# A change to a kernel

A Trainium2 kernel in raw Bass. Each change is traced through the code before it is run; then its result is given, and at the end why.

## The inputs

From the reference program:

~~~python
kernel_name = 'mk_gnn_preln_d2_gnn_r64_84ae25'
~~~

The reference program's inputs, by name, type and shape:

~~~text
x: float32 [50000, 128]
src: int32 [12500]
dst: int32 [12500]
edge_type_16: int32 [12500]
edge_type_5: int32 [12500]
L0_gnn_Ws: float32 [5, 128, 128]
L0_gnn_bs: float32 [5, 128]
L1_gnn_weight1: float32 [8, 128, 128]
L1_gnn_comp1: float32 [16, 8]
L1_gnn_root1: float32 [128, 128]
L1_gnn_bias1: float32 [128]
L1_gnn_ln1_g: float32 [128]
L1_gnn_ln1_b: float32 [128]
L1_gnn_weight2: float32 [8, 128, 128]
L1_gnn_comp2: float32 [16, 8]
L1_gnn_root2: float32 [128, 128]
L1_gnn_bias2: float32 [128]
L1_gnn_ln2_g: float32 [128]
L1_gnn_ln2_b: float32 [128]
~~~

## The kernel

This version passes the check below. Parts that the changes do not touch are left out, as marked.

~~~python
from contextlib import ExitStack
import concourse.bass as bass
from concourse import mybir
ALU = mybir.AluOpType
ACT = mybir.ActivationFunctionType
AX = mybir.AxisListType
F32 = mybir.dt.float32
BF16 = mybir.dt.bfloat16
I32 = mybir.dt.int32
N = 50000
E = 12500
D = 128
R1 = 16
B1 = 8
HEAD = 32
P = 125
TG = 4
NT = E // P
# ... lines 19 to 26 stand in the diff
NS = 4
NQ = 3
NX = 4
SRC_, DST_, OUT_ = 0, 1, 2
def gnn_kernel(nc, x, src, dst_ext, dst_both, et_both, et5, w0, b0, v1, comp1, root1, bias1, g1, be1,
               v2, comp2, root2, bias2, g2, be2, out):
    ctx = ExitStack()
    with ctx:
        def sb(name, shape, dt=F32):
            return ctx.enter_context(nc.sbuf_tensor(name, shape, dt))
        def sem(name):
            return ctx.enter_context(nc.semaphore(name))
        def dram(name, shape, dt=F32):
# ... lines 40 to 61 stand in the diff
        wt = sb("wt", [128, 2, 9, 128])
        wsum = sb("wsum", [128, 18])
# ... lines 64 to 69 left out
        bpart = sb("bpart", [96, 2, 128], BF16)
        bias = sb("bias", [96, 2, TG, 128], BF16)
# ... lines 72 to 102 stand in the diff
        coef = sb("coef", [P, NT, R1])
        coef3 = sb("coef3", [P, NT, 48], BF16)
# ... lines 105 to 117 left out
        nowidx = sb("nowidx", [P, 2, 2 * TG], I32)
        nowout = sb("nowout", [P, TG], I32)
# ... lines 120 to 139 left out
        mv_y = sb("mv_y", [P, TG, 6])
        mv_t = sb("mv_t", [P, TG, 6])
# ... lines 142 to 149 stand in the diff
        ld_cnt = [sem("ld_cnt0"), sem("ld_cnt1")]
        pool_const, dve_const = sem("pool_const"), sem("dve_const")
        prep = sem("prep")
        w_ready = sem("w_ready")
# ... lines 154 to 166 stand in the diff
        d_sq, d_sd1, d_rs1, d_yn = sem("d_sq"), sem("d_sd1"), sem("d_rs1"), sem("d_yn")
        d_ynT, d_t, d_z = sem("d_ynT"), sem("d_t"), sem("d_z")
# ... lines 169 to 171 left out
        now_ready = sem("now_ready")
        g_s = [sem("g_s0"), sem("g_s1")]
# ... lines 174 to 177 left out
        s_norm = [sem("s_norm0"), sem("s_norm1")]
        t_x1 = [sem("t_x10"), sem("t_x11")]
# ... lines 180 to 193 left out
        out_now = sem("out_now")
# ... lines 195 to 216 left out
        def is_last(i):
            return type(i) is int and i == NG - 1
        def reuse(eng, s, n):
            if type(n) is not int or n > 0:
                eng.wait_ge(s, n)
        def counted(eng, reg):
            eng.reg_add(reg, reg, 1)
            return eng.snap(reg)
        def column(ap, i):
            return ap[:, i, :] if type(i) is int else ap[:, bass.ds(i, 1), :].squeeze(1)
# ... lines 227 to 250 left out
        def ahead2(i, k, q):
            return None if type(i) is int and i > NG - 3 else (i + 2, k + 1, q)
        def message_group(kind, i, k, q, l):
            return ahead2(i, k, q) if l and kind == "N" else ahead(i, k, q)
        turn_bank = [E1, D1]
        def uses(q):
            return (NG + 1) // 2 if q == 0 else NG // 2
        def merged(*streams):
            at = [((j + 0.5) / len(s), n, x) for n, s in enumerate(streams) for j, x in enumerate(s)]
            return [x for _, _, x in sorted(at, key=lambda a: a[:2])]
        def stream(kind, n, sub=0):
# ... lines 262 to 272 stand in the diff
        THIRD = dict(Z=0, Y=1, X=2)
        START = stream("X", 7, 0) + merged(stream("Y", 6), stream("X", 7, 1))
# ... lines 275 to 277 left out
        def _(sp):
            sp.dma_start(raw[:, SRC_, :], src.rearrange("(t p) -> t p", p=P)).then_inc(ld_idx, 16)
            sp.dma_start(raw[:, DST_, :], dst_ext[1:1 + E].rearrange("(t p) -> t p", p=P)).then_inc(ld_idx, 16)
            sp.dma_start(raw[:, OUT_, :], dst_ext[2:2 + E].rearrange("(t p) -> t p", p=P)).then_inc(ld_idx, 16)
            def load_x(n, r):
                sp.dma_start(xin[:, r, :, :], dense_rows(x, n)).then_inc(d_x[r], 16)
            def store_out(item):
                n, _, par, _, r = item
# ... lines 286 to 294 left out
            for l, (b, g, be, comp) in enumerate(((bias1, g1, be1, comp1), (bias2, g2, be2, comp2))):
# ... lines 296 to 299 left out
                sp.wait_ge(dve_const, 1)
                sp.dma_start(take[96:96 + R1, 2 + BLK + l * B1:2 + BLK + (l + 1) * B1], comp).then_inc(ld_w, 16)
# ... lines 302 to 305 left out
            def load_count(i, q):
                for h, p0 in ((0, 0), (1, 32), (0, 64)):
                    sp.dma_start(dstb[p0:p0 + 32, q, :],
                                 dst_both[h, bass.ds(i * GE, GE + 1)].partition_broadcast(32)).then_inc(ld_cnt[q], 16)
                for h, p0 in ((0, 0), (1, 32), (0, 96)):
                    sp.dma_start(et5b[p0:p0 + 32, q, :],
                                 et_both[h, bass.ds(i * GE, GE)].partition_broadcast(32)).then_inc(ld_cnt[q], 16)
# ... lines 313 to 318 stand in the diff
                    reuse(sp, cnt_hot, i)
                    load_count(i + 1, 1 - q)
                ((last, _, _),) = steps_p(i, k, q, four)
                store_out(last)
            each_four(sp, pass_p, 4, 1)
            def load_edges(i, q):
                sp.dma_start(dstb[:, q, :], dst_ext[bass.ds(i * GE, GE + 1)].partition_broadcast(128)).then_inc(ld_e[q], 16)
                sp.dma_start(et5b[:, q, :], et5[bass.ds(i * GE, GE)].partition_broadcast(128)).then_inc(ld_e[q], 16)
# ... lines 327 to 329 left out
            def store_sources(i, k, q):
                sp.wait_ge(s_norm[q], k + 1)
                sp.dma_start(rows_of(tab1, E, i), ne[:, :, :]).then_inc(st_ns, 16)
            store_sources(0, 0, 0)
            def pass_a(i, k, q):
                (last, _, _), (last1, _, _) = steps_a(i, k, q)
                if type(i) is not int or i < NG - 2:
                    sp.wait_ge(dve_const, 1)
# ... lines 338 to 341 left out
                sp.wait_ge(t_x1[q], k + 1)
# ... lines 343 to 357 left out
            def pass_b(i, k, q, four):
# ... lines 359 to 364 left out
                sp.wait_ge(dve_const, 1)
# ... lines 366 to 375 left out
            def pass_c(i, k, q):
                if not is_last(i):
                    sp.wait_ge(dve_const, 1)
# ... lines 379 to 384 left out
        def _(pool):
            pool_reg = pool.alloc_register("pool_reg")
# ... lines 387 to 402 stand in the diff
            nc.gpsimd.affine_select(out=anti_t[:, :], in_=anti_t[:, :], compare_op=ALU.not_equal, fill=1.0,
                                    base=-(NT - 1), pattern=[[1, NT]], channel_multiplier=1)
            nc.gpsimd.affine_select(out=anti[:, :], in_=anti[:, :], compare_op=ALU.not_equal, fill=1.0,
                                    base=-(P - 1), pattern=[[1, 128]], channel_multiplier=1).then_inc(pool_const, 1)
            for m in range(3):
                if m:
                    pool.wait_ge(pool_const, m + 1)
                nc.gpsimd.affine_select(out=sel[:, :, :], in_=sel[:, :, :], compare_op=ALU.not_equal, fill=1.0,
                                        base=-R1 * m, pattern=[[-1, R1], [0, 128]], channel_multiplier=1
                                        ).then_inc(pool_const, 1)
            pool.wait_ge(pool_const, 4)
# ... lines 414 to 501 stand in the diff
                        in_offset=bass.IndirectOffsetOnAxis(ap=nowidx[:, q, j:j + 1], axis=0),
                    ).then_inc(g_s[q], 16)
            pool.wait_ge(st_ns, 16 * NG)
            pool.wait_ge(st_nt, 16 * NG)
            pool.wait_ge(t_x1[0], uses(0))
            pool.wait_ge(t_x1[1], uses(1))
            gather_m(tab1, 0, 0, 0, 0)
            gather_m(tab1, 1, 0, 1, 0)
            def pass_b(i, k, q, four):
                for x_ in ORDER_B:
                    if x_[0] == "I" and ahead2(i, k, q):
                        gather_m(tab1, *ahead2(i, k, q), 0)
# ... lines 514 to 516 left out
            def scatter(i, q):
# ... lines 518 to 524 stand in the diff
                for j in range(TG):
                    pool.indirect_dma_start(
                        out=out, out_offset=bass.IndirectOffsetOnAxis(ap=nowout[:, j:j + 1], axis=0),
                        in_=x1b[:, q, j, :], in_offset=None, bounds_check=N - 1, oob_is_err=False,
# ... lines 529 to 540 left out
        def _(act):
# ... lines 542 to 559 left out
            def bring(dst, src_, ready, n, done, func):
                act.wait_ge(ready, n)
                nc.scalar.activation(dst, src_, func).then_inc(done, 1)
# ... lines 563 to 566 left out
            def dense(x_, steps):
# ... lines 568 to 571 left out
                n, _, _, _, r = item
# ... lines 573 to 609 left out
            def pass_a(i, k, q):
                n = i + 1
                for x_ in ORDER_A:
                    kind, j, _ = x_
# ... lines 614 to 617 left out
                    elif (kind, j) == ("G", 0):
                        squares(E1, sq_e, mv_y, s_y, n, s_sq, s_sd1)
# ... lines 620 to 623 left out
                        normalize(ne2, x1e, mv_t, t_rs, n, t_norm)
# ... lines 625 to 634 stand in the diff
                              coef_turned, n, coef_ready, ACT.Copy)
# ... lines 636 to 639 left out
            def messages(x_, group, l):
                if group is None:
# ... lines 642 to 676 left out
        def _(pe):
            pe_reg = pe.alloc_register("pe_reg")
# ... lines 679 to 686 stand in the diff
                for j in range(TG):
# ... lines 688 to 731 left out
            for n_, x_ in enumerate(START):
# ... lines 733 to 757 stand in the diff
                        for t_ in range(TG):
                            t = nc.tensor.matmul(E1[0:P, t_ * 32:t_ * 32 + 2 + BLK + R1],
# ... lines 760 to 771 stand in the diff
                i, k, q = group
                n = i + 1
                if j == 4:
                    pe.wait_ge(s_norm[q], k + 1)
                    reuse(pe, s_yn, i)
                    turn_rows(E1, ne).then_inc(s_hT, 1)
                elif j == 6:
                    pe.wait_ge(s_h, n)
                    reuse(pe, t_mean, i)
                    nc.tensor.matmul(E2[:, 0:GE], w0t[:, :], fe[:, 0, :], start=True, stop=True).then_inc(s_m0, 1)
                    rows_out(E1, fe[:, 0, :], 0).then_inc(s_y, 1)
                elif j == 8:
                    pe.wait_ge(agg_ready, n)
                    turn_back(E2, agg[:, 0, :]).then_inc(agg_T, 1)
            for j in range(9):
                edges(j, (0, 0, 0))
            def pass_a(i, k, q):
                n = i + 1
                for x_ in ORDER_A:
                    kind, j, _ = x_
# ... lines 792 to 795 left out
                    elif (kind, j) == ("G", 6):
# ... lines 797 to 825 stand in the diff
                        t.then_inc(coef_turned, 1)
            each_group(pe, pass_a)
            def messages(x_, group, l):
                if group is None:
# ... lines 830 to 832 left out
                if x_[0] == "N":
                    if j == 0:
                        pe.wait_ge(g_s[q], (k + 1 + (1 + l) * uses(q)) * 64)
# ... lines 836 to 840 left out
                elif j < B1 + NQ:
                    b = j - NQ
                    if b == 0:
                        pe.wait_ge(dve_const, 1)
# ... lines 845 to 852 left out
            def edge_rows(x_, i, k, q, l):
# ... lines 854 to 859 left out
                elif j == 2:
                    pe.wait_ge(m_sum, n)
                    turn_back(E2, total).then_inc(m_y, 1)
                elif j == 5:
                    pe.wait_ge(m_yn, n)
                    turn_rows(E2, ye).then_inc(m_ynT, 1)
                elif j == 8 and l:
                    pe.wait_ge(m_z, n)
                    turn_back(E2, fo).then_inc(m_back, 1)
            def two_halves(order, l):
# ... lines 870 to 883 left out
                    each_group(pe, one, 3)
# ... lines 885 to 891 stand in the diff
            two_halves(ORDER_C, 1)
        @block.vector
        def _(dve):
            v = nc.vector
            steps = [0]
            def own_step(ins):
                steps[0] += 1
                ins.then_inc(prep, 1)
                dve.wait_ge(prep, steps[0])
            for t in (ident, identb, anti):
# ... lines 902 to 909 stand in the diff
            v.memset(carryc[:, :], 0.0)
            v.memset(runs[0:64, :], 0.0)
            v.memset(runs[64:128, :], 1.0)
            for r in range(4):
                v.memset(blockno[r * HEAD:(r + 1) * HEAD, :], float(r))
            v.memset(carry[:, :], 0.0).then_inc(dve_const, 1)
            dve.wait_ge(dve_const, 2)
# ... lines 917 to 944 stand in the diff
            def moments(rows, st, mv, var):
                taken = counted(dve, stats_reg)
# ... lines 947 to 949 left out
                dve.wait_ge(dve_const, 1)
# ... lines 951 to 962 left out
            def scale_rows(dst, b, mv, done):
                v.tensor_tensor(dst[:, :, :], rows4(b), mv[:, :, INV:INV + 1].to_broadcast([P, TG, D]),
                                ALU.mult).then_inc(done, 1)
            def leaky(dst, t_, ready, n, done):
                dve.wait_ge(ready, n)
                v.scalar_tensor_tensor(dst, t_, SLOPE, t_, ALU.mult, ALU.max).then_inc(done, 1)
            def dense(x_, steps_):
# ... lines 970 to 990 left out
                elif (kind, j) == ("Z", 6):
                    dve.wait_ge(d_back, n)
                    reuse(dve, d_st[par], h * 16)
                    v.tensor_tensor(outr[:, par, :, :], xin[:, r, :, :], rows4(D3), ALU.add).then_inc(d_out, 1)
# ... lines 995 to 1006 left out
            own_step(v.tensor_tensor(brow[:, :, :], brow[:, :, :], bsum[:, :].unsqueeze(2).to_broadcast([128, 2, 128]),
                                     ALU.subtract))
            for m in range(3):
                own_step(v.tensor_copy(bpart[:, :, :], brow[0:96, :, :]))
                for l in range(2):
                    v.tensor_copy(bias[32 * m:32 * m + 1, l, :, :],
                                  bpart[32 * m:32 * m + 1, l, :].unsqueeze(1).to_broadcast([1, TG, 128]))
# ... lines 1014 to 1037 stand in the diff
                        v.tensor_tensor(contc[:, :], dstb[:, q, 1:GE + 1], dstb[:, q, 0:GE], ALU.is_equal)
                        v.tensor_scalar(hotc[:, :], et5b[:, q, :], relno[:, :], None, ALU.is_equal).then_inc(cnt_hot, 1)
                    elif (kind, j) == ("C", 1):
                        dve.wait_ge(cnt_hot, n)
                        reuse(dve, cnt_carry, i)
                        v.tensor_tensor_scan(runc[:, :], contc[:, :], hotc[:, :], carryc[:, :],
                                             ALU.mult, ALU.add).then_inc(cnt_run, 1)
                    elif (kind, j) == ("C", 2):
                        dve.wait_ge(cnt_run, n)
                        v.tensor_copy(carryc[:, :], runc[:, GE - 1:GE]).then_inc(cnt_carry, 1)
                        v.scalar_tensor_tensor(prodc[:, :], hotc[:, :], runs[:, :], runc[:, :], ALU.max, ALU.mult
                                               ).then_inc(cnt_prods, 1)
                    elif (kind, j) == ("C", 4):
# ... lines 1051 to 1060 stand in the diff
                    return
                i, k, q = group
                n = i + 1
                if j == 0:
                    dve.wait_ge(g_s[q], (k + 1) * 64)
# ... lines 1066 to 1073 left out
                elif j == 7:
# ... lines 1075 to 1080 left out
                    v.tensor_tensor_scan(agg[:, 0, :], grp(cont, i, GE), msg[:, :], carry[:, 2:3],
                                         ALU.mult, ALU.add).then_inc(agg_ready, 1)
                elif j == 8:
                    dve.wait_ge(agg_ready, n)
# ... lines 1085 to 1104 stand in the diff
                if m < 2:
                    own_step(v.tensor_tensor(coef[:, :, :], coef[:, :, :], coef3[:, :, m * R1:(m + 1) * R1],
                                             ALU.subtract))
            for j in range(3, 9):
                edges(j, (0, 0, 0))
            def pass_a(i, k, q):
                n = i + 1
                for x_ in ORDER_A:
                    kind, j, _ = x_
# ... lines 1114 to 1124 left out
                    elif (kind, j) == ("G", 1):
# ... lines 1126 to 1128 left out
                        v.tensor_tensor(x1e[:, :, :], gat[:, q, TG:2 * TG, :], mean[:, :, :], ALU.add
                                        ).then_inc(t_x1[q], 1)
                        inverse(mv_y, s_sd1, n, s_rs1)
                        reuse(dve, st_zs, 16 * i)
                        scale_rows(ye, E1, mv_y, s_yn)
                    elif (kind, j) == ("G", 2):
                        dve.wait_ge(t_x1[q], k + 1)
# ... lines 1136 to 1162 stand in the diff
            def messages(x_, group, l):
                if group is None:
# ... lines 1165 to 1167 left out
                if x_[0] == "N":
# ... lines 1169 to 1179 left out
                elif j == B1 + NQ:
                    dve.wait_ge(m_mm, (m + 1) * B1)
                    reuse(dve, carried, m + NG)
                    v.tensor_tensor_scan(agg[:, q, :], grp(cont, i, GE), E1[:, 0:GE], carry[:, l:l + 1],
                                         ALU.mult, ALU.add).then_inc(m_agg, 1)
# ... lines 1185 to 1261 left out
~~~

## The check

Each version is built for the chip and then run in the instruction-level simulator with its race detector on. The run must end, and the outputs must be finite and agree with the reference within bounds. A version can fail by a data race, a semaphore race, a deadlock, NaN or inf, wrong values, a read of memory that it has not written, or a refusal by the build. The simulator fills memory that was never written with NaN and refuses most reads of bytes that still belong to an earlier tile.

## Change 1, to the kernel above

~~~diff
--- before.py
+++ after.py
@@ -19,8 +19,6 @@
 NG = NT // TG
 GE = TG * P
 NI = N // GE
-LOB = 256
-HIC = 98
 BLK = 4
 EPS = 1e-5
 SLOPE = 0.1
@@ -40,22 +38,20 @@
             return nc.dram_tensor(name, shape, dt).ap()
         tab1 = dram("tab1", [2 * E, D])
         tab2 = dram("tab2", [2 * E, D])
+        node_row = dram("node_row", [N, 1], I32)
         x1_dram = dram("x1_dram", [E, D])
         own1_dram = dram("own1_dram", [D, E])
         own2_dram = dram("own2_dram", [D, E])
         ident = sb("ident", [128, 128])
         identb = sb("identb", [128, 128], BF16)
+        no_row = sb("no_row", [P, N // P], I32)
         anti = sb("anti", [128, 128])
         anti_t = sb("anti_t", [NT, NT])
         sel = sb("sel", [48, R1, 128], BF16)
         ones = sb("ones", [128, 128])
         onesb = sb("onesb", [128, 128], BF16)
-        zerob = sb("zerob", [48, HIC], BF16)
-        iota_lo = sb("iota_lo", [P, LOB])
         relno = sb("relno", [128, 1])
         runs = sb("runs", [128, 1])
-        rowno = sb("rowno", [P, 1])
-        tileno = sb("tileno", [P, NT])
         slotno = sb("slotno", [P, NT])
         blockno = sb("blockno", [128, 1])
         epst = sb("epst", [128, 1])
@@ -72,31 +68,24 @@
         take = sb("take", [128, 2 + BLK + 2 * B1])
         raw = sb("raw", [NT, 3, P], I32)
         rawf = sb("rawf", [NT, 3, P])
-        part = sb("part", [NT, 4, P], I32)
-        turn = sb("turn", [NT, 7, P])
+        turn = sb("turn", [NT, 3, P])
         lastf = sb("lastf", [NT, P])
         gidx = sb("gidx", [P, NG, 2 * TG], I32)
         sidx = sb("sidx", [P, NG, TG], I32)
-        tidx = sb("tidx", [P, NG, TG], I32)
-        meta = sb("meta", [P, NG, 6 * TG])
-        metat = sb("metat", [P, 5 * TG])
-        metag = sb("metag", [P, 5 * TG])
+        tidx = sb("tidx", [P, NG, 2 * TG], I32)
         found = sb("found", [P, NT])
-        foundi = sb("foundi", [P, NT], I32)
+        nowrow = sb("nowrow", [P, 2, 2 * TG], I32)
+        nowsrc = sb("nowsrc", [P, 2, TG], I32)
+        rowsrc = sb("rowsrc", [P, 2, TG], I32)
         hit = sb("hit", [P, NT])
         slotf = sb("slotf", [P, NT])
-        res = sb("res", [P, TG])
-        hot_hi = sb("hot_hi", [P, TG, 2 * HIC], BF16)
-        hot_lo = sb("hot_lo", [P, 2, TG, LOB], BF16)
-        hot_hit = sb("hot_hit", [HIC, TG * 2, 128], BF16)
-        node_tab = sb("node_tab", [HIC, 2, 2, LOB], BF16)
-        junk = sb("junk", [P, TG, LOB], BF16)
         dstb = sb("dstb", [128, 2, GE + 1], I32)
         et5b = sb("et5b", [128, 2, GE], I32)
         scaled = sb("scaled", [128, NS, GE])
         contc, hotc, runc, prodc = (scaled[:, m, :] for m in range(4))
         carryc = sb("carryc", [128, 1])
         flip = sb("flip", [NT, P])
+        cnt_all = sb("cnt_all", [P, NT, 2 + BLK + R1])
         cnt_f = sb("cnt_f", [P, NT])
         cnt_b = sb("cnt_b", [P, NT])
         rdeg = sb("rdeg", [P, NT, BLK])
@@ -142,8 +131,6 @@
         bank = [ctx.enter_context(nc.psum_tensor(f"bank{i}", [128, 512], F32)) for i in range(8)]
         D1, D2, D3, E1, E2, E3 = bank[0:6]
         hot_bank = bank[6]
-        look_bank = [bank[6], bank[7]]
-        table_bank = lambda v, c: bank[6 + v][0:HIC, c * LOB:(c + 1) * LOB]
         coef_bank = bank[5:8]
         rows4 = lambda b: b[0:P, :].rearrange("p (t f) -> p t f", f=D)
         ld_idx, ld_w = sem("ld_idx"), sem("ld_w")
@@ -154,13 +141,12 @@
         idx_split, idx_turned, idx_ready = sem("idx_split"), sem("idx_turned"), sem("idx_ready")
         cnt_hot, cnt_run, cnt_prods, cnt_summed, cnt_saved, cnt_carry = (
             sem("cnt_hot"), sem("cnt_run"), sem("cnt_prods"), sem("cnt_summed"), sem("cnt_saved"), sem("cnt_carry"))
-        cnt_flipped, flip_saved = sem("cnt_flipped"), sem("flip_saved")
+        bwd_ready, cnt_flipped, flip_saved = sem("bwd_ready"), sem("cnt_flipped"), sem("flip_saved")
         coef_now, coef_turned, coef_ready = sem("coef_now"), sem("coef_turned"), sem("coef_ready")
-        meta_now, metag_now, tab_high, tab_hot, tab_added, tab_sum, tab_ready = (
-            sem("meta_now"), sem("metag_now"), sem("tab_high"), sem("tab_hot"), sem("tab_added"), sem("tab_sum"), sem("tab_ready"))
-        hot_ready, hot_turned, hot_saved, looked, looked_used, found_now = (
-            sem("hot_ready"), sem("hot_turned"), sem("hot_saved"), sem("looked"), sem("looked_used"), sem("found_now"))
-        slots_ready, meta_ready = sem("slots_ready"), sem("meta_ready")
+        tab_cleared, row_now, row_stored = sem("tab_cleared"), sem("row_now"), sem("row_stored")
+        src_now, found_now = sem("src_now"), sem("found_now")
+        looked = [sem("looked0"), sem("looked1")]
+        slots_ready, dests_ready = sem("slots_ready"), sem("dests_ready")
         d_x = [sem(f"d_x{r}") for r in range(NX)]
         stats, d_var, d_sd, d_rs, d_norm = (sem("stats"), sem("d_var"), sem("d_sd"), sem("d_rs"), sem("d_norm"))
         d_hT, d_h, d_y = sem("d_hT"), sem("d_h"), sem("d_y")
@@ -262,11 +248,10 @@
             return [(kind, j, sub) for j in range(n)]
         def steps_in(text):
             return [(x[0], int(x[1:].rstrip("'")), int(x[-1] == "'")) for x in text.split()]
-        ORDER_P = steps_in("C0 X0 Z0 X1 C1 Z1 C2 Y0 Z2 C3 T0 X2 Y1 T1 Y2 T2 Z3 X3 Z4 T3 Z5 Y3 Y4 X4 X5 C4 Z6 Y5 "
-                           "X6 T4")
-        ORDER_A = steps_in("G0 E0 Z0 X0 Y0 L0 X1 L1 L2 E1 Z1 Z2 Y1 X2 Y2 Z3 G1 Y3 Z4 X3 E2 Y4 L3 E3 Z5 X4 G2 "
-                           "I0 X5 Z6 Y5 X6 L4 I1 G3 E4 Z0' Z1' L5 Z2' Y0' E5 X0' L6 G4 Z3' E6 X1' Y1' G5 X2' "
-                           "Z4' X3' Y2' G6 Y3' Z5' X4' L7 E7 G7 Y4' E8 X5' Y5' Z6' X6'")
+        ORDER_P = steps_in("Z2 C0 X0 Z0 Y0 X1 Z3 C1 Z1 Y1 C2 Y2 Y3 X2 C3 Z4 Y4 Z5 C4 X3 Y5 X4 Z6 X6 X5")
+        ORDER_A = steps_in("X0 Y0 Z0 E1 Z2 E0 Y1 Y2 Z1 G0 X2 E2 Z5 X4 X1 Z4 Z3 Y5 X0' Y3 X3 Y4 E3 G1 L0 X5 X6 "
+                           "I0 X1' E4 Z2' Z0' L6 L5 Z6 Y0' G3 E6 Z5' E5 G2 Z1' Z3' X2' G4 Y2' Y1' X4' G5 X3' Z4' "
+                           "G6 E7 Y3' Z6' X6' X5' Y5' E8 L7 I1 G7 Y4'")
         ORDER_B = steps_in("X0 Z0 N0 N1 X1 Z1 U0 U1 M0 Y0 M1 Z2 U2 M2 M3 U3 Y1 M4 U4 M5 M6 I0 M7 Y2 X2 M8 Z3 X3 "
                            "U5 Y3 Z4 Y4 X4 M9 U6 M10 X5 Z5 U7 Y5 M11 Z6 X6")
         ORDER_C = steps_in("M0 M1 U0 U1 M2 M3 U2 U3 M4 U4 M5 M6 U5 M7 U6 U7 M8 U8 N0 N1 M9 U9 N2 M10 M11")
@@ -313,6 +298,7 @@
                 sp.dma_start(et5b[64:96, q, :], et5[bass.ds(i * GE, GE)].partition_broadcast(32)).then_inc(ld_cnt[q], 16)
             sp.wait_ge(pool_const, 1)
             load_count(0, 0)
+            sp.dma_start(node_row.rearrange("(p c) o -> p (c o)", p=P), no_row[:, :]).then_inc(tab_cleared, 16)
             def pass_p(i, k, q, four):
                 if not is_last(i):
                     sp.wait_ge(dve_const, 1)
@@ -387,16 +373,21 @@
             pool.reg_mov(pool_reg, 0)
             out_reg = pool.alloc_register("out_reg")
             pool.reg_mov(out_reg, 0)
+            row_reg = pool.alloc_register("row_reg")
+            pool.reg_mov(row_reg, 0)
+            used_reg = [pool.alloc_register("used0"), pool.alloc_register("used1")]
+            for reg in used_reg:
+                pool.reg_mov(reg, 0)
+            look_reg = pool.alloc_register("look_reg")
+            pool.reg_mov(look_reg, 0)
             pool.wait_ge(dve_const, 1)
             nc.gpsimd.affine_select(out=ident[:, :], in_=ident[:, :], compare_op=ALU.not_equal, fill=1.0,
                                     base=0, pattern=[[-1, 128]], channel_multiplier=1)
             nc.gpsimd.affine_select(out=identb[:, :], in_=identb[:, :], compare_op=ALU.not_equal, fill=1.0,
                                     base=0, pattern=[[-1, 128]], channel_multiplier=1)
             exact = dict(allow_small_or_imprecise_dtypes=True)
-            nc.gpsimd.iota(iota_lo[:, :], [[1, LOB]], base=0, channel_multiplier=0, **exact)
-            nc.gpsimd.iota(rowno[:, :], [[0, 1]], base=0, channel_multiplier=1, **exact)
-            nc.gpsimd.iota(tileno[:, :], [[LOB // 2, NT]], base=LOB // 2, channel_multiplier=0, **exact)
             nc.gpsimd.iota(slotno[:, :], [[P, NT]], base=E, channel_multiplier=1, **exact)
+            nc.gpsimd.iota(tidx[:, :, TG:2 * TG], [[TG * P, NG], [P, TG]], base=0, channel_multiplier=1)
             nc.gpsimd.iota(relno[:, :], [[0, 1]], base=0, channel_multiplier=1, **exact)
             nc.gpsimd.iota(dstb[:, :, :], [[0, 2], [1, GE + 1]], base=0, channel_multiplier=0)
             nc.gpsimd.memset(epst[:, :], EPS)
@@ -414,88 +405,106 @@
             nc.gpsimd.affine_select(out=take[:, 2:2 + BLK], in_=take[:, 2:2 + BLK], compare_op=ALU.not_equal,
                                     fill=1.0, base=-64, pattern=[[-1, BLK]], channel_multiplier=1
                                     ).then_inc(pool_const, 1)
-            def counter(name):
-                reg = pool.alloc_register(name)
-                pool.reg_mov(reg, 0)
-                return reg
-            def next_of(reg, by=1):
-                pool.reg_add(reg, reg, by)
-                return pool.snap(reg)
-            added_reg = counter("added")
-            meta_reg = pool.alloc_register("meta_reg")
-            pool.reg_mov(meta_reg, 0)
-            def parts_of(i):
-                copies = counted(pool, meta_reg)
-                nc.gpsimd.tensor_copy(metag[:, :], column(meta, i)[:, 0:5 * TG]).then_inc(metag_now, 1)
-                return copies
-            def now(i, q, ap, c0, n):
-                copies = counted(pool, pool_reg)
-                nc.gpsimd.tensor_copy(nowidx[:, q, c0:c0 + n], column(ap, i)).then_inc(now_ready, 1)
-                return copies
             def gather_x(i, k, q, j0):
                 for j in range(j0, j0 + TG):
                     pool.indirect_dma_start(
                         out=gat[:, q, j, :], out_offset=None, in_=x,
                         in_offset=bass.IndirectOffsetOnAxis(ap=nowidx[:, q, j:j + 1], axis=0),
                     ).then_inc((g_s if j < TG else g_d)[q], 16)
-            def gather_sources(i, k, q):
+            def next_indices(ap, i, q, n):
+                nc.gpsimd.tensor_copy(nowidx[:, q, 0:n], column(ap, i)).then_inc(now_ready, 1)
+            def next_sources(i, k, q):
+                reuse(pool, g_s[q], 64 * k)
                 reuse(pool, g_d[q], 64 * k)
                 pool.wait_ge(idx_ready, 1)
-                copies = now(i, q, gidx, 0, 2 * TG)
+                next_indices(gidx, i, q, 2 * TG)
+            def gather_sources(i, k, q):
+                copied = counted(pool, pool_reg)
+                again = type(k) is not int or k > 0
+                used = counted(pool, used_reg[q]) if again else 0
                 pool.wait_ge(idx_split, 1)
-                reuse(pool, s_norm[q], k)
-                pool.wait_ge(now_ready, copies)
+                if again:
+                    pool.wait_ge(s_norm[q], used)
+                pool.wait_ge(now_ready, copied)
                 gather_x(i, k, q, 0)
             def gather_dests(i, k, q):
+                again = type(k) is not int or k > 0
+                used = pool.snap(used_reg[q]) if again else 0
                 pool.wait_ge(idx_split, 1)
-                reuse(pool, t_x1[q], k)
+                if again:
+                    pool.wait_ge(t_x1[q], used)
                 gather_x(i, k, q, TG)
+            def next_rows(i, q):
+                if type(i) is not int or i > 1:
+                    pool.wait_ge(row_stored, 64 * (i - 1))
+                pool.wait_ge(dests_ready, 1)
+                nc.gpsimd.tensor_copy(nowrow[:, q, :], column(tidx, i)).then_inc(row_now, 1)
+            def store_rows(i, q):
+                copied = counted(pool, row_reg)
+                pool.wait_ge(tab_cleared, 16)
+                pool.wait_ge(row_now, copied)
+                for j in range(TG):
+                    pool.indirect_dma_start(
+                        out=node_row, out_offset=bass.IndirectOffsetOnAxis(ap=nowrow[:, q, j:j + 1], axis=0),
+                        in_=nowrow[:, q, TG + j:TG + j + 1], in_offset=None, bounds_check=N - 1, oob_is_err=False,
+                    ).then_inc(row_stored, 16)
+            def next_lookup(i, q):
+                if type(i) is not int or i > 1:
+                    pool.wait_ge(found_now, i - 1)
+                pool.wait_ge(idx_ready, 1)
+                nc.gpsimd.tensor_copy(nowsrc[:, q, :], column(gidx, i)[:, 0:TG]).then_inc(src_now, 1)
+            def look_up(i, q):
+                copied = counted(pool, look_reg)
+                pool.wait_ge(idx_split, 1)
+                pool.wait_ge(src_now, copied)
+                for j in range(TG):
+                    pool.indirect_dma_start(
+                        out=rowsrc[:, q, j:j + 1], out_offset=None, in_=node_row,
+                        in_offset=bass.IndirectOffsetOnAxis(ap=nowsrc[:, q, j:j + 1], axis=0),
+                    ).then_inc(looked[q], 16)
+            def save_found(i, k, q):
+                pool.wait_ge(looked[q], (k + 1) * 64)
+                nc.gpsimd.tensor_copy(found[:, bass.ds(i * TG, TG)], rowsrc[:, q, :]).then_inc(found_now, 1)
+            next_sources(0, 0, 0)
             gather_sources(0, 0, 0)
             gather_dests(0, 0, 0)
+            next_sources(1, 0, 1)
             gather_sources(1, 0, 1)
             gather_dests(1, 0, 1)
+            next_sources(2, 1, 0)
+            next_lookup(0, 0)
+            next_rows(0, 0)
             def pass_p(i, k, q, four):
-                for x_ in ORDER_P:
-                    kind, j, _ = x_
-                    if kind == "T" and j < TG:
-                        again = type(i) is not int or i > 0
-                        if j == 0:
-                            pool.wait_ge(meta_ready, 1)
-                            reuse(pool, tab_high, i * TG)
-                            there = parts_of(i)
-                        free = next_of(added_reg) if again else None
-                        pool.wait_ge(meta_ready, 1)
-                        if again:
-                            pool.wait_ge(tab_added, free)
-                        pool.wait_ge(metag_now, there)
-                        nc.gpsimd.tensor_scalar(hot_hi[:, j, :], iota_lo[:, 0:2 * HIC],
-                                                metag[:, 2 * TG + j:2 * TG + j + 1], None,
-                                                ALU.is_equal).then_inc(tab_high, 1)
+                if not is_last(i):
+                    next_rows(i + 1, 1 - q)
+                store_rows(i, q)
             each_four(pool, pass_p, 4, 1)
+            pool.wait_ge(row_stored, 16 * TG * NG)
             def pass_a(i, k, q):
                 for x_ in ORDER_A:
                     kind, j, _ = x_
                     if kind == "I" and ahead2(i, k, q):
-                        (gather_dests if j else gather_sources)(*ahead2(i, k, q))
+                        if j == 0:
+                            gather_sources(*ahead2(i, k, q))
+                        else:
+                            gather_dests(*ahead2(i, k, q))
+                            if type(i) is not int or i < NG - 3:
+                                next_sources(i + 3, k + 1 + q, 1 - q)
                     elif (kind, j) == ("L", 0):
-                        pool.wait_ge(tab_ready, 1)
-                        reuse(pool, looked_used, i)
-                        there = parts_of(i)
-                        pool.wait_ge(tab_ready, 1)
-                        pool.wait_ge(metag_now, there)
-                        for t_ in range(TG):
-                            nc.gpsimd.tensor_scalar(hot_lo[:, 0, t_, :], iota_lo[:, :],
-                                                    metag[:, TG + t_:TG + t_ + 1], None, ALU.is_equal)
-                            t = nc.gpsimd.tensor_scalar(hot_hi[:, t_, :], iota_lo[:, 0:2 * HIC],
-                                                        metag[:, t_:t_ + 1], None, ALU.is_equal)
-                        t.then_inc(hot_ready, 1)
+                        if type(i) is not int or i > 0:
+                            save_found(i - 1, k - 1 + q, 1 - q)
+                        look_up(i, q)
+                        if not is_last(i):
+                            next_lookup(i + 1, 1 - q)
             each_group(pool, pass_a, 3)
+            save_found(NG - 1, NG // 2, 0)
             def gather_m(tab, i, k, q, l):
                 reuse(pool, m_gT[q], k + (uses(q) if l else 0))
                 pool.wait_ge(slots_ready, 1)
-                copies = now(i, q, sidx, 0, TG)
+                next_indices(sidx, i, q, TG)
+                copied = counted(pool, pool_reg)
                 pool.wait_ge(idx_split, 1)
-                pool.wait_ge(now_ready, copies)
+                pool.wait_ge(now_ready, copied)
                 for j in range(TG):
                     pool.indirect_dma_start(
                         out=gat[:, q, j, :], out_offset=None, in_=tab,
@@ -518,7 +527,7 @@
                 reuse(pool, st_out, 16 * TG * i)
                 done = counted(pool, out_reg)
                 pool.wait_ge(slots_ready, 1)
-                nc.gpsimd.tensor_copy(nowout[:, :], column(tidx, i)).then_inc(out_now, 1)
+                nc.gpsimd.tensor_copy(nowout[:, :], column(tidx, i)[:, 0:TG]).then_inc(out_now, 1)
                 pool.wait_ge(slots_ready, 1)
                 pool.wait_ge(out_now, done)
                 pool.wait_ge(m_out, done)
@@ -625,10 +634,6 @@
                     elif (kind, j) == ("G", 7):
                         reuse(act, st_h, 16 * i)
                         bring(fo[:, :], E3[:, 0:GE], t_hT, n, t_h, ACT.Relu)
-                    elif (kind, j) == ("L", 2):
-                        bring(hot_hit[:, :, 0:P],
-                              hot_bank[0:HIC, :].bitcast(BF16).rearrange("p (c e) -> p c e", e=128)[:, :, 0:P],
-                              hot_turned, n, hot_saved, ACT.Copy)
                     elif (kind, j) == ("L", 7):
                         bring(grp(coeft, i, GE).rearrange("p (t e) -> p t e", e=P),
                               hot_bank[0:48, :].bitcast(BF16).rearrange("p (t e) -> p t e", e=128)[:, 0:TG, 0:P],
@@ -679,8 +684,8 @@
             pe.reg_mov(pe_reg, 0)
             pe.wait_ge(pool_const, 5)
             pe.wait_ge(idx_split, 1)
-            for m in range(7):
-                t = nc.tensor.transpose((E1, E2)[m // 4][0:P, (m % 4) * 128:(m % 4) * 128 + NT], turn[:, m, :],
+            for m in range(3):
+                t = nc.tensor.transpose(E1[0:P, m * 128:m * 128 + NT], turn[:, m, :],
                                         ident[0:NT, 0:NT])
             t.then_inc(idx_turned, 1)
             def turn_rows(b, rows):
@@ -733,25 +738,11 @@
                 if n_ == BARE:
                     pe.wait_ge(w_ready, 1)
                 dense(x_, [(None, first_items(x_), first_items(x_))] * 2)
-            def table_zero(**flags):
-                for v in range(2):
-                    t = nc.tensor.matmul(bank[6 + v][0:HIC, :], zerob[0:48, 0:HIC],
-                                         sel[:, 0:4, :].rearrange("p c e -> p (c e)"), **flags)
-                return t
-            table_zero(start=True, stop=False)
             def pass_p(i, k, q, four):
                 for x_ in ORDER_P:
                     kind, j, _ = x_
                     if kind in "XYZ":
                         dense(x_, steps_p(i, k, q, four))
-                    elif kind == "T" and j > 0:
-                        pe.wait_ge(tab_hot, i * TG + j)
-                        pe.wait_ge(tab_high, i * TG + j)
-                        for v in range(2):
-                            for c in range(2):
-                                t = nc.tensor.matmul(table_bank(v, c), hot_hi[:, j - 1, c * HIC:(c + 1) * HIC],
-                                                     hot_lo[:, v, j - 1, :], start=False, stop=False)
-                        t.then_inc(tab_added, 1)
                     elif (kind, j) == ("C", 3):
                         pe.wait_ge(cnt_prods, i + 1)
                         reuse(pe, cnt_saved, i)
@@ -760,12 +751,10 @@
                                                  prodc[:, t_ * P:(t_ + 1) * P], take[:, :], start=True, stop=True)
                         t.then_inc(cnt_summed, 1)
             each_four(pe, pass_p, 4, 1)
-            table_zero(start=False, stop=True).then_inc(tab_sum, 1)
-            pe.wait_ge(cnt_saved, NG)
+            pe.wait_ge(bwd_ready, 1)
             nc.tensor.matmul(E3[0:NT, 0:P], cnt_b[:, :], anti[0:P, 0:P], start=True, stop=True).then_inc(cnt_flipped, 1)
             pe.wait_ge(flip_saved, 1)
             nc.tensor.matmul(E3[0:P, 128:128 + NT], flip[:, :], anti_t[:, :], start=True, stop=True).then_inc(cnt_flipped, 1)
-            pe.wait_ge(tab_ready, 1)
             def edges(j, group):
                 if group is None:
                     return
@@ -797,29 +786,10 @@
                         pe.wait_ge(t_norm, n)
                         reuse(pe, t_h, i)
                         turn_rows(E3, ne2).then_inc(t_hT, 1)
-                    elif (kind, j) == ("L", 1):
-                        pe.wait_ge(hot_ready, n)
+                    elif (kind, j) == ("L", 6):
+                        pe.wait_ge(dve_const, 1)
                         reuse(pe, coef_ready, i)
-                        turned = hot_bank[0:HIC, :].bitcast(BF16).rearrange("p (c e) -> p c e", e=128)
-                        for t_ in range(TG):
-                            for c in range(2):
-                                t = nc.tensor.transpose(turned[:, 2 * t_ + c, 0:P],
-                                                        hot_hi[:, t_, c * HIC:(c + 1) * HIC], identb[0:P, 0:P])
-                        t.then_inc(hot_turned, 1)
-                    elif (kind, j) == ("L", 3):
-                        pe.wait_ge(hot_saved, n)
-                        reuse(pe, looked_used, i)
-                        for t_ in range(TG):
-                            b = look_bank[t_ // 2][0:P, (t_ % 2) * LOB:(t_ % 2 + 1) * LOB]
-                            for c in range(2):
-                                for v in range(2):
-                                    t = nc.tensor.matmul(b, hot_hit[:, 2 * t_ + c, 0:P], node_tab[:, v, c, :],
-                                                         start=(c == 0 and v == 0), stop=(c == 1 and v == 1))
-                        t.then_inc(looked, 1)
-                    elif (kind, j) == ("L", 6):
-                        copied = counted(pe, pe_reg)
-                        pe.wait_ge(dve_const, 1)
-                        pe.wait_ge(coef_now, copied)
+                        pe.wait_ge(coef_now, n)
                         turned = hot_bank[0:48, :].bitcast(BF16)
                         for t_ in range(TG):
                             t = nc.tensor.transpose(turned[:, t_ * 128:t_ * 128 + P], coef3g[:, t_, :], identb[0:P, 0:P])
@@ -885,7 +855,6 @@
                 else:
                     each_four(pe, one, 2, 7)
             pe.wait_ge(coef_ready, NG)
-            pe.wait_ge(looked_used, NG)
             pe.wait_ge(t_h, NG)
             two_halves(ORDER_B, 0)
             pe.wait_ge(m_tt, NG)
@@ -902,8 +871,8 @@
                 v.memset(t[:, :], 0.0)
             v.memset(sel[:, :, :], 0.0)
             v.memset(anti_t[:, :], 0.0)
+            v.memset(no_row[:, :], -1)
             v.memset(take[:, :], 0.0).then_inc(dve_const, 1)
-            v.memset(zerob[:, :], 0.0)
             v.memset(ones[:, :], 1.0)
             v.memset(onesb[:, :], 1.0)
             v.memset(bias[:, :, :, :], 0.0)
@@ -917,28 +886,19 @@
             v.memset(take[0:32, 0:1], 1.0)
             v.memset(take[32:64, 1:2], 1.0).then_inc(dve_const, 1)
             dve.wait_ge(ld_idx, 48)
-            v.tensor_copy(rawf[:, :, :], raw[:, :, :])
-            for m in range(2):
-                v.tensor_single_scalar(part[:, 2 * m, :], raw[:, m, :], 8, ALU.logical_shift_right)
-                own_step(v.tensor_single_scalar(part[:, 2 * m + 1, :], raw[:, m, :], LOB - 1, ALU.bitwise_and))
+            own_step(v.tensor_copy(rawf[:, :, :], raw[:, :, :]))
             v.tensor_copy(turn[:, 0:2, :], rawf[:, 0:2, :])
             own_step(v.tensor_tensor(lastf[:, :], rawf[:, DST_, :], rawf[:, OUT_, :], ALU.is_equal))
-            v.scalar_tensor_tensor(turn[:, 2, :], lastf[:, :], float(1 << 20), rawf[:, DST_, :], ALU.mult, ALU.add)
-            v.tensor_copy(turn[:, 3:7, :], part[:, :, :])
-            own_step(v.tensor_copy(rawf[:, 2, :], part[:, 2, :]))
-            v.scalar_tensor_tensor(turn[:, 5, :], lastf[:, :], 1024.0, rawf[:, 2, :],
-                                   ALU.mult, ALU.add).then_inc(idx_split, 1)
+            v.scalar_tensor_tensor(turn[:, 2, :], lastf[:, :], float(1 << 20), rawf[:, DST_, :], ALU.mult, ALU.add
+                                   ).then_inc(idx_split, 1)
             dve.wait_ge(idx_turned, 1)
-            tb = lambda m: (E1, E2)[m // 4][0:P, (m % 4) * 128:(m % 4) * 128 + NT].rearrange("p (g t) -> p g t", t=TG)
+            tb = lambda m: E1[0:P, m * 128:m * 128 + NT].rearrange("p (g t) -> p g t", t=TG)
             v.tensor_copy(gidx[:, :, 0:TG], tb(0))
             v.tensor_copy(gidx[:, :, TG:2 * TG], tb(1)).then_inc(idx_ready, 1)
-            v.tensor_copy(tidx[:, :, :], tb(2))
-            for m in range(4):
-                v.tensor_copy(meta[:, :, m * TG:(m + 1) * TG], tb(3 + m))
+            v.tensor_copy(tidx[:, :, 0:TG], tb(2)).then_inc(dests_ready, 1)
             for r in range(1, 4):
-                v.tensor_scalar(relno[32 * r:32 * r + 32, :], relno[32 * r:32 * r + 32, :], -32.0 * r, None, ALU.add)
-            v.tensor_copy(meta[:, :, 4 * TG:5 * TG], tileno[:, :].rearrange("p (g t) -> p g t", t=TG)
-                          ).then_inc(meta_ready, 1)
+                own_step(v.tensor_scalar(relno[32 * r:32 * r + 32, :], relno[32 * r:32 * r + 32, :], -32.0 * r, None,
+                                         ALU.add))
             MEAN, VAR, SHIFT, SUM, ROOT, INV = range(6)
             stats_reg = dve.alloc_register("stats_reg")
             dve.reg_mov(stats_reg, 0)
@@ -1014,24 +974,12 @@
                 own_step(v.tensor_tensor(brow[0:96, :, :], brow[0:96, :, :], bpart[:, :, :], ALU.subtract))
             v.tensor_copy(bsum[:, :], bsum[:, :]).then_inc(w_ready, 1)
             start(START[BARE:])
-            def one_hots(i, kinds):
-                v.tensor_copy(metat[:, 0:kinds * TG], column(meta, i)[:, 0:kinds * TG]).then_inc(meta_now, 1)
             def pass_p(i, k, q, four):
                 n = i + 1
                 for x_ in ORDER_P:
                     kind, j, _ = x_
                     if kind in "XYZ":
                         dense(x_, steps_p(i, k, q, four))
-                    elif kind == "T" and j < TG:
-                        if j == 0:
-                            reuse(dve, tab_hot, i * TG)
-                            one_hots(i, 5)
-                            dve.wait_ge(meta_now, n)
-                        reuse(dve, tab_added, i * TG + (j + 1 - TG))
-                        c = lambda m: metat[:, m * TG + j:m * TG + j + 1]
-                        v.tensor_scalar(hot_lo[:, 0, j, :], iota_lo[:, :], c(3), c(4), ALU.is_equal, ALU.mult)
-                        v.tensor_scalar(hot_lo[:, 1, j, :], iota_lo[:, :], c(3), rowno[:, :],
-                                        ALU.is_equal, ALU.mult).then_inc(tab_hot, 1)
                     elif (kind, j) == ("C", 0):
                         dve.wait_ge(ld_cnt[q], (k + 1) * 112)
                         reuse(dve, cnt_summed, i)
@@ -1051,10 +999,7 @@
                         dve.wait_ge(cnt_summed, n)
                         g = E1[0:P, 0:TG * 32].rearrange("p (t c) -> p t c", c=32)
                         now = bass.ds(i * TG, TG)
-                        v.tensor_copy(cnt_f[:, now], g[:, :, 0])
-                        v.tensor_copy(cnt_b[:, now], g[:, :, 1])
-                        v.tensor_copy(rdeg[:, now, :], g[:, :, 2:2 + BLK])
-                        v.tensor_copy(coef[:, now, :], g[:, :, 2 + BLK:2 + BLK + R1]).then_inc(cnt_saved, 1)
+                        v.tensor_copy(cnt_all[:, now, :], g[:, :, 0:2 + BLK + R1]).then_inc(cnt_saved, 1)
             each_four(dve, pass_p, 4, 1)
             def edges(j, group):
                 if group is None:
@@ -1085,20 +1030,17 @@
                     v.tensor_copy(carry[:, 2:3], agg[:, 0, GE - 1:GE]).then_inc(carried, 1)
             for j in range(3):
                 edges(j, (0, 0, 0))
-            dve.wait_ge(tab_sum, 1)
-            for v_ in range(2):
-                for c in range(2):
-                    t = v.tensor_copy(node_tab[:, v_, c, :], table_bank(v_, c))
-            t.then_inc(tab_ready, 1)
             dve.wait_ge(cnt_saved, NG)
-            own_step(v.tensor_scalar(rdeg[:, :, :], rdeg[:, :, :], 1.0, None, ALU.max))
+            v.tensor_copy(cnt_b[:, :], cnt_all[:, :, 1]).then_inc(bwd_ready, 1)
+            v.tensor_copy(cnt_f[:, :], cnt_all[:, :, 0])
+            own_step(v.tensor_scalar(rdeg[:, :, :], cnt_all[:, :, 2:2 + BLK], 1.0, None, ALU.max))
             own_step(v.reciprocal(rdeg[:, :, :], rdeg[:, :, :]))
             dve.wait_ge(cnt_flipped, 1)
             v.tensor_copy(flip[:, :], E3[0:NT, 0:P]).then_inc(flip_saved, 1)
             dve.wait_ge(cnt_flipped, 2)
             own_step(v.scalar_tensor_tensor(cnt_f[:, :], cnt_f[:, :], -1.0, E3[0:P, 128:128 + NT], ALU.add, ALU.add))
             own_step(v.reciprocal(cnt_b[:, :], cnt_f[:, :]))
-            own_step(v.tensor_tensor(coef[:, :, :], coef[:, :, :],
+            own_step(v.tensor_tensor(coef[:, :, :], cnt_all[:, :, 2 + BLK:2 + BLK + R1],
                                      cnt_b[:, :].unsqueeze(2).to_broadcast([P, NT, R1]), ALU.mult))
             for m in range(3):
                 own_step(v.tensor_copy(coef3[:, :, m * R1:(m + 1) * R1], coef[:, :, :]))
@@ -1136,27 +1078,13 @@
                         moments(x1e, st_t, mv_t, t_var)
                     elif (kind, j) == ("G", 4):
                         scale_and_shift(mv_t, t_sd, n, t_rs)
-                    elif (kind, j) == ("L", 4):
-                        dve.wait_ge(looked, n)
-                        for t_ in range(TG):
-                            t = v.tensor_tensor_reduce(
-                                junk[:, t_, :], look_bank[t_ // 2][0:P, (t_ % 2) * LOB:(t_ % 2 + 1) * LOB],
-                                hot_lo[:, 0, t_, :], 1.0, 0.0, ALU.mult, ALU.add, res[:, t_:t_ + 1])
-                        t.then_inc(looked_used, 1)
-                        dve.wait_ge(looked_used, n)
-                        v.tensor_copy(found[:, bass.ds(i * TG, TG)], res[:, :]).then_inc(found_now, 1)
                     elif (kind, j) == ("L", 5):
                         reuse(dve, coef_turned, i)
                         v.tensor_copy(coef3g[:, :, :], coef3[:, bass.ds(i * TG, TG), :]).then_inc(coef_now, 1)
             each_group(dve, pass_a)
             dve.wait_ge(found_now, NG)
-            own_step(v.tensor_copy(foundi[:, :], found[:, :]))
-            own_step(v.tensor_single_scalar(foundi[:, :], foundi[:, :], 7, ALU.logical_shift_right))
-            own_step(v.tensor_copy(hit[:, :], foundi[:, :]))
-            own_step(v.scalar_tensor_tensor(slotf[:, :], hit[:, :], float(P - 128), found[:, :], ALU.mult, ALU.add))
-            own_step(v.tensor_scalar(slotf[:, :], slotf[:, :], -float(P), None, ALU.add))
-            own_step(v.tensor_tensor(slotf[:, :], slotf[:, :], slotno[:, :], ALU.subtract))
-            own_step(v.tensor_scalar(hit[:, :], hit[:, :], 0.5, None, ALU.is_gt))
+            own_step(v.tensor_scalar(hit[:, :], found[:, :], -0.5, None, ALU.is_gt))
+            own_step(v.tensor_tensor(slotf[:, :], found[:, :], slotno[:, :], ALU.subtract))
             own_step(v.tensor_tensor(slotf[:, :], slotf[:, :], hit[:, :], ALU.mult))
             own_step(v.tensor_tensor(slotf[:, :], slotf[:, :], slotno[:, :], ALU.add))
             v.tensor_copy(sidx[:, :, :], slotf[:, :].rearrange("p (g t) -> p g t", t=TG)).then_inc(slots_ready, 1)
~~~

### Trace

1. The hunks in order.
   - Constants `LOB` and `HIC` go.
   - DRAM `node_row` [50000,1] I32 and SBUF `no_row` [125,400] arrive; the one-hot, meta and table buffers go. `turn` shrinks to 3 planes and `tidx` grows to [P,25,8]. `nowrow`, `nowsrc`, `rowsrc`, `cnt_all` arrive.
   - `look_bank` and `table_bank` go. Semaphores `tab_cleared`, `row_now`, `row_stored`, `src_now`, `looked[2]`, `dests_ready`, `bwd_ready` come in.
   - `ORDER_P` and `ORDER_A` are reordered.
   - SP clears `node_row`.
   - Pool gets registers, an iota into `tidx`, split index copies, scatters and lookups.
   - ACT loses L2. PE loses the table matmuls, L1, L3 and the waits `tab_ready` and `looked_used`.
   - DVE drops the splits and one-hots, merges the count copies, and shortens the slot arithmetic.

2. Values. The iota gives `tidx[p,g,4+j] = 500g+125j+p`, the edge number t*125+p. The old path decoded (t+1)*128+p to the same number: subtract 3*(t+1), then 125. A miss is now -1, tested by `found > -0.5`. The slot is `(found-slotno)*hit+slotno`, so a hit gives the edge and a miss gives E+edge. All values are far below 2^24, so fp32 is exact.

3. Can two edges scatter to one node? `turn[:,2]` adds 1<<20 where DST equals the next destination, so those indices exceed `bounds_check=N-1` and drop. With destinations grouped, as the counting by runs presumes, one writer per node remains. The repeated-index warning does not bite.

4. Table clear. `v.memset(no_row, -1)` precedes the `take` memset that increments `dve_const`. Pool waits for that before `pool_const` reaches 1, and SP waits for `pool_const` 1 before its DMA. The view is 125*400 = 50000, complete. Each `store_rows` waits `tab_cleared` 16, the full DMA count. Every entry is thus written before lookup.

5. Scatter buffers. Prologue: `next_rows(0,0)`, so `row_now`=1. Pass 0: `next_rows(1,1)` has no `row_stored` wait and takes slot 1 fresh; `store_rows(0)` waits `row_now`≥1. Pass 1: `next_rows(2,0)` waits `row_stored`≥64, exactly what was issued by then, so slot 0 is free. Pass 10: `next_rows(11,1)` waits 640 with 640 issued. Pass 24: no next; `store_rows` waits 25. After the loop 1600 = 16*4*25. No partial DMA count can satisfy any of these waits early.

6. Operands of those copies: `tidx[:, :, 0:4]` comes from DVE under `dests_ready`. The upper half comes from Pool's own iota, before the `pool_const` increments that Pool itself waits on. Each Q7 core reads its own partitions. The DVE write of the lower half follows PE's `pool_const` 5 wait through `idx_turned`.

7. Lookups. Pass 0 L0: `look_up(0,0)` waits `src_now` 1, then `next_lookup(1,1)`. Pass 1: `save_found(0,0,0)` waits `looked[0]`≥64; `look_up(1,1)`; `next_lookup(2,0)` waits `found_now`≥1. Pass 2: `save_found(1,0,1)`, `look_up(2,0)` overwrites `rowsrc[0]`, whose reader finished under `found_now`≥1. Pass 13 (k=6,q=1): `save_found(12,6,0)` waits 448 = 7*64. End: `save_found(24,12,0)` waits 832 = 13*64. DVE waits 25. `nowsrc` slots are freed by the same `looked` wait.

8. Does a register loop reach i=0 there? `type(i) is not int or i > 0` would then save group -1. The body of `each_group` is left out, so this is not closed by printed code. A pair loop with tail 3 admits either head 0 or head 2. It stays the main residual doubt.

9. Source indices. `now_ready` counts 1 (group 0), 2 (group 1), 3 (group 2) in the prologue. Then in pass i, `gather_sources(i+2)` counts to i+3 before `next_sources(i+3)` adds another. For i=5 (k=2,q=1), group 8 needs k'=4: `k+1+q`=4, and `g_s[0]`≥256 covers groups 0, 2, 4, 6, all issued. At i=21, `next_sources(24)` runs; at 22 it stops, while the gather of 24 still runs. There are 25 copies and 25 counts, so `gather_m` continues at 26. `used_reg[q]` reaches k for group k of that parity, which matches the old `s_norm[q]` and `t_x1[q]` values. The snap for destinations follows the increment in the same pass.

10. Orders. `Z2` now stands before `Z0`, and `Z5` before `Z3`. Only order within one engine's filtered list matters. On the printed parts, PE takes E4, E6, ACT G0, DVE G1 and G2, PE G6, ACT G7: all ascending. `L6 L5` is PE waiting on DVE, which has no intervening dependence on PE's L6. E4, E6 and E8 stay ascending. For X, Y and Z the engine assignments are mostly left out. The swapped pairs can all be met by a three-engine rotation, for example Z5 on PE with Z3 on ACT and Z4 on DVE. Nothing printed contradicts it. `X0'` before `X3` depends on unseen buffering.

11. Counts. `cnt_all` takes g columns 0:22 inside strides of 32, all written by the PE matmul of width 22. DVE waits `cnt_saved` 25, copies `cnt_b` with `bwd_ready`, and PE waits on that before reading it. `cnt_b` is overwritten only after `cnt_flipped`. `cnt_f` is read after later waits on the same engine. `coef` is written from `cnt_all`.

12. Removed waits. `tab_ready` on PE guarded banks 6 and 7, now free of tables. E1 reads by the count copy finish before `bwd_ready`, so the later `turn_rows(E1, ne)` is ordered. `looked_used` guarded banks 6 and 7; `coef_ready` NG still covers bank 6, and bank 7 has no printed reader. E3's flip result is read before the DVE work leading to `t_norm`. `coef_now` ≥ n equals the old counter, one per group.

13. Start-up. Three transposes fit E1: 2*128+100 = 356 columns. C3's later write of E1 waits `cnt_prods`, behind DVE's index reads. The relation-number adjustments use `own_step`, keeping `prep` counts consistent. SBUF shrinks overall.

14. Weighing: the arithmetic, double buffers and semaphore totals agree. The riskiest new access is the `node_row` gather after scatters; `pool.wait_ge(row_stored, 16 * TG * NG)` closes it. Residual risks are a deadlock or buffer clash from the reordered dense stages, then the group -1 save. The forecast is that the version passes.

Verdict before the run: it passes the check (chance of passing: 73 in 100).

### Result

The version passed the check. It also gave the right result on a Trainium2 chip.

## Why change 1 passed

A near version failed with a data race:

~~~text
RaceCondition: Single-core race (core 0)
READ(rawf) without proper synchronization with prior op WRITE(rawf) which is DVE instruction #21, but this READ is only synchronized with DVE instructions through #18.
Prior Instruction I-6299 : DVE TensorCopy wait:S[ld_idx]>=48 out=[dt.float32@rawf_set:[[375, 100], [1, 375]]] in=[dt.int32@raw_set:[[375, 100], [1, 375]]] 
Current Instruction I-6300 : DVE TensorCopy out=[dt.float32@turn_set:[[375, 100], [1, 250]]] in=[dt.float32@rawf_set:[[375, 100], [1, 250]]] 
~~~

From that version to this one:

~~~diff
--- before.py
+++ after.py
@@ -429,6 +429,9 @@
                 gather_x(i, k, q, 0)
             def gather_dests(i, k, q):
+                again = type(k) is not int or k > 0
+                used = pool.snap(used_reg[q]) if again else 0
                 pool.wait_ge(idx_split, 1)
-                reuse(pool, t_x1[q], k)
+                if again:
+                    pool.wait_ge(t_x1[q], used)
                 gather_x(i, k, q, TG)
             def next_rows(i, q):
@@ -869,6 +872,6 @@
             v.memset(sel[:, :, :], 0.0)
             v.memset(anti_t[:, :], 0.0)
+            v.memset(no_row[:, :], -1)
             v.memset(take[:, :], 0.0).then_inc(dve_const, 1)
-            v.memset(no_row[:, :], -1)
             v.memset(ones[:, :], 1.0)
             v.memset(onesb[:, :], 1.0)
@@ -884,5 +887,5 @@
             v.memset(take[32:64, 1:2], 1.0).then_inc(dve_const, 1)
             dve.wait_ge(ld_idx, 48)
-            v.tensor_copy(rawf[:, :, :], raw[:, :, :])
+            own_step(v.tensor_copy(rawf[:, :, :], raw[:, :, :]))
             v.tensor_copy(turn[:, 0:2, :], rawf[:, 0:2, :])
             own_step(v.tensor_tensor(lastf[:, :], rawf[:, DST_, :], rawf[:, OUT_, :], ALU.is_equal))
~~~

The easiest place to break is the start of the index path on the Vector engine. `v.tensor_copy(turn[:, 0:2, :], rawf[:, 0:2, :])` reads what the copy just before it wrote. In the passing kernel the write of `rawf` was followed by `own_step(v.tensor_single_scalar(part[:, 2 * m + 1, :], ...))`, whose wait on `prep` covers a later instruction of the same in-order engine, so `rawf` was complete before `turn` read it. The change deletes the `part` splits and their waits with them.

The near version kept the bare `v.tensor_copy(rawf[:, :, :], raw[:, :, :])`. Its message names exactly this pair: the `TensorCopy` writing `rawf` is DVE instruction #21, and the next one, writing `turn`, is synchronized only through #18. This version has `own_step(v.tensor_copy(rawf[:, :, :], raw[:, :, :]))`, which increments `prep` and waits on it, so the following reads of `rawf` are ordered.

The deciding rule is in the message and in the Trainium skill's VectorE page: the drain between two Vector instructions does not make a same-engine read-after-write safe. The later read of `lastf` has its own `own_step`. The near version on a chip is not run; this version gave the right result there.

The trace in hindsight. The forecast was right. The forecast rested on steps 2, 5, 7 and 9, whose values and counts recompute: 640, 1600, 448, 832, 256, and 25 index copies. The riskiest place was missed: step 13 checks `own_step` only for the relation-number adjustments, and no step asks what orders the `turn` copy after the `rawf` copy once the `part` waits are gone. Step 14 names the `node_row` gather instead. Step 8 (group -1) and step 10 (dense stages, engine assignments guessed) rested on left-out lines; the pass shows no failure from either. Step 12's bank 7 remark also rests on left-out readers.

To carry over. When a change deletes Vector instructions that carried a semaphore wait, look at each neighbouring write and the next read of it on the same engine, and find the wait that now orders them.
